# A change to a kernel

A Trainium2 kernel in raw Bass. Each change is traced through the code before it is run; then its result is given, and at the end why.

## The inputs

From the reference program:

~~~python
kernel_name = 'mk_gnn_resnorm_d2_gnn_r32_b40e53'
~~~

The reference program's inputs, by name, type and shape:

~~~text
x: float32 [1250, 512]
src: int32 [20000]
dst: int32 [20000]
edge_attr_32: float32 [20000, 32]
edge_attr_4: float32 [20000, 4]
L0_gnn_W: float32 [512, 512]
L0_gnn_b: float32 [512]
L0_gnn_a: float32 [1024, 1]
L1_gnn_W_pre0: float32 [128, 128]
L1_gnn_b_pre0: float32 [128]
L1_gnn_W_pre1: float32 [128, 128]
L1_gnn_W_nd0: float32 [128, 128]
L1_gnn_b_nd0: float32 [128]
L1_gnn_W_nd1: float32 [128, 128]
L1_gnn_W_g1: float32 [256, 256]
L1_gnn_b_g1: float32 [256]
L1_gnn_W_g2: float32 [256, 256]
L1_gnn_b_g2: float32 [256]
L1_gnn_W_f1: float32 [32, 32]
L1_gnn_W_f2: float32 [32, 512]
L1_gnn_W_s1: float32 [384, 32]
L1_gnn_W_s2: float32 [32, 512]
L1_gnn_W_o0: float32 [128, 128]
L1_gnn_b_o0: float32 [128]
L1_gnn_W_o1: float32 [128, 128]
~~~

## The kernel

This version passes the check below. Parts that the changes do not touch are left out, as marked.

~~~python
import numpy as np
import concourse.bass as bass
from concourse import mybir
from contextlib import ExitStack
F32 = mybir.dt.float32
F32R = mybir.dt.float32r
I32 = mybir.dt.int32
ALU = mybir.AluOpType
ACT = mybir.ActivationFunctionType
AX = mybir.AxisListType
N, D, E = 1250, 512, 20000
MUL, HID, EA, SH = 128, 32, 32, 4
P = 128
# ... lines 14 to 23 stand in the diff
XT = D + 2
TC, ONE = D, D + 1
TW = D + 3 * MUL
R = 4
U = 8
assert NG % U == 0 and U % R == 0
# ... lines 30 to 36 stand in the diff
    with ctx:
        def sb(name, shape, dt=F32, scope=ctx):
            return scope.enter_context(nc.sbuf_tensor(name, shape, dt))
        def sem(name):
            return ctx.enter_context(nc.semaphore(name))
        def after(eng, s_, count):
            if not (isinstance(count, int) and count <= 0):
                eng.wait_ge(s_, count)
        slots_d = nc.dram_tensor("slots_d", [P * NT, ROW], F32, kind="Internal").ap()
        f_d = nc.dram_tensor("f_d", [NG * 2 * ROW, P], F32, kind="Internal").ap()
        xt_d = nc.dram_tensor("xt_d", [NPAD, XT], F32, kind="Internal").ap()
        tab_d = nc.dram_tensor("tab_d", [NPAD, TW], F32, kind="Internal").ap()
        ident = sb("ident", [P, P])
        below = sb("below", [P, P])
        ones = sb("ones", [P, P])
        iota_i = sb("iota_i", [P, P], I32)
        iota = sb("iota", [P, P])
        half = sb("half", [P, 1])
        pcol_i = sb("pcol_i", [P, 1], I32)
        pcol = sb("pcol", [P, 1])
        epsc = sb("epsc", [P, 1])
        W_sb = sb("W_sb", [P, 4, D])
        b_bc = sb("b_bc", [P, D])
# ... lines 60 to 71 left out
        wg2 = sb("wg2", [P, 2, 2 * P])
        ws1 = sb("ws1", [P, 3, HID])
        ws1ab = sb("ws1ab", [P, HID])
        ws1c = sb("ws1c", [P, HID])
# ... lines 76 to 82 stand in the diff
        xt = sb("xt", [P, NB, D])
        s_bc = sb("s_bc", [P, NB, P])
        acc = sb("acc", [P, NB, D + 1])
        x1 = sb("x1", [P, NB, D])
        selfx = xt
        p1h = sb("p1h", [P, NB, 3 * MUL], F32R)
        p1l = sb("p1l", [P, NB, 3 * MUL], F32R)
# ... lines 90 to 98 stand in the diff
        prev = sb("prev", [EP, NB], scope=sorting)
        rowtot = sb("rowtot", [EP, NB], scope=sorting)
        ones10 = sb("ones10", [P, NB], scope=sorting)
        ngf = sb("ngf", [P, NB], scope=sorting)
        ngi = sb("ngi", [P, NB], I32, scope=sorting)
        ngincl = sb("ngincl", [P, NB], scope=sorting)
        start = sb("start", [P, NB], scope=sorting)
        off = sb("off", [P, NB], scope=sorting)
        slot = sb("slot", [EP, EC], scope=sorting)
# ... lines 108 to 114 stand in the diff
        stage_pos = sb("stage_pos", [EP, 2, NS], I32, scope=sorting)
        wa = sb("wa", [P, 4, 2], scope=sorting)
        wa_bc = sb("wa_bc", [P, 2, D], scope=sorting)
        junk = sb("junk", [P, D], scope=sorting)
        score = sb("score", [P, 2, NB], scope=sorting)
        score0 = sb("score0", [P, 2], scope=sorting)
        wf_diag = x1[:, 0, 0:P]
        att = x1[0:EP, 1, :]
        attT = x1[:, 2, 0:4 * EP]
        lf = x1[0:EP, 3, :]
# ... lines 125 to 127 left out
        ps = ctx.enter_context(nc.psum_tensor("ps", [P, 8, 512], F32))
        consts = sem("consts")
        pool_c = sem("pool_c")
        in_e = sem("in_e")
# ... lines 132 to 142 stand in the diff
        sbc_ready = sem("sbc_ready")
        rowtot_ready = sem("rowtot_ready")
        base_ready = sem("base_ready")
        xt_ready = sem("xt_ready")
        xt_out = sem("xt_out")
        vc = sem("vc")
        vn = [0]
        def link(eng, ins):
# ... lines 151 to 245 stand in the diff
        att_ready = sem("att_ready")
        att_turned = sem("att_turned")
        attT_ready = sem("attT_ready")
        hf_ready = sem("hf_ready")
        hf_abs = sem("hf_abs")
        hf_exp = sem("hf_exp")
        hf_ln = sem("hf_ln")
        hf_used = sem("hf_used")
        issue_a = sem("issue_a")
        xs_ready = sem("xs_ready")
# ... lines 256 to 262 stand in the diff
                step(b, b)
            attention()
            for b in range(2, 4):
                step(b, b - 2)
# ... lines 267 to 270 left out
            with eng.Fori(3, NBATCH // 2) as i:
# ... lines 272 to 274 left out
            for q in range(NB - 4, NB):
                embed(q)
        NLOADS = 20
        loads = [0]
# ... lines 279 to 288 stand in the diff
                                           lf.rearrange("p (c n) -> p c n", n=EA), ALU.max, ALU.add).then_inc(hf_used, 1)
                    v.wait_ge(hf_used, b + 1)
                    v.sem_inc(staged, 1)
                def attention():
                    link(v, v.tensor_scalar(cnt[:, :], iota[:, 0:NG], start[:, 1:2], None, ALU.is_ge))
                    for q in range(2, NB):
                        link(v, v.scalar_tensor_tensor(cnt[:, :], iota[:, 0:NG], start[:, q:q + 1], cnt[:, :], ALU.is_ge, ALU.add))
                    link(v, v.tensor_copy(gblk[:, :], cnt[:, :]))
                    v.wait_ge(in_a, 48)
# ... lines 298 to 304 left out
                    v.sem_inc(wa_ready, 1)
                def scores():
                    v.wait_ge(wabc_ready, 2)
                    v.wait_ge(in_x, 32)
# ... lines 309 to 314 left out
                    v.sem_inc(score_ready, 1)
                    v.memset(xrow[:, ONE:ONE + 1], 1.0)
                    v.wait_ge(in_w, 16 * NLOADS)
                    v.tensor_tensor(ws1ab[:, :], ws1[:, 0, :], ws1[:, 1, :], ALU.add)
                    v.tensor_scalar(ws1c[:, :], ws1[:, 2, :], 1.0 / 3.0, None, ALU.mult)
                    v.tensor_scalar(w2[2 * HID:P, 3 * P:D], w2[2 * HID:P, 3 * P:D], 1.0 / 3.0 ** 0.5, None, ALU.mult)
                def embed(q):
                    v.wait_ge(xw_ready, q + 1)
                    after(v, xt_out, q * 16)
                    v.tensor_tensor(xrow[:, 0:D], ps[:, 0, :], b_bc[:, :], ALU.add)
                    v.tensor_scalar(xrow[:, TC:TC + 1], score[:, 1, bass.ds(q, 1)], 1.0, None, ALU.mult).then_inc(xt_ready, 1)
# ... lines 326 to 343 stand in the diff
                    act.wait_ge(att_turned, b + 1)
                    after(act, hf_ready, b)
                    act.activation(attT, ps[:, 5, 0:4 * EP], ACT.Copy).then_inc(attT_ready, 1)
                    act.wait_ge(hf_ready, b + 1)
                    after(act, hf_used, b)
                    act.activation(lf, ps[0:EP, 6, :], ACT.Abs).then_inc(hf_abs, 1)
# ... lines 350 to 352 left out
                    act.activation(lf, lf, ACT.Ln, scale=0.5, bias=half[0:EP, 0:1]).then_inc(hf_ln, 1)
                def attention():
# ... lines 355 to 372 left out
                    act.activation(wa_bc[:, :, :], ps[:, 0:2, :], ACT.Copy).then_inc(wabc_ready, 1)
                def scores():
                    act.wait_ge(sbc_ready, 1)
                    act.activation(s_bc[:, :, :].rearrange("p b n -> p (b n)"),
                                   ps[:, 2:5, :].rearrange("p b n -> p (b n)")[:, 0:NB * P], ACT.Copy).then_inc(sbc_ready, 1)
                def embed(q):
                    after(act, xs_turned, q)
                    act.sem_inc(issue_a, 1)
                    act.activation(xs, xt[:, bass.ds(q, 1), :].rearrange("p b n -> p (b n)"), ACT.Copy).then_inc(xs_ready, 1)
                    act.wait_ge(xs_turned, q + 1)
                    after(act, xw_ready, q)
                    act.activation(xsT, ps[:, 7, :], ACT.Copy).then_inc(xsT_ready, 1)
# ... lines 385 to 390 stand in the diff
                    after(pe, attT_ready, b)
                    for q in range(4):
                        mm = pe.transpose(ps[:, 5, EP * q:EP * q + EP], att[:, P * q:P * q + P], ident[0:EP, 0:EP])
                    mm.then_inc(att_turned, 1)
                    pe.wait_ge(attT_ready, b + 1)
                    after(pe, hf_used, b)
                    for q in range(4):
                        mm = pe.matmul(ps[0:EP, 6, P * q:P * q + P], attT[:, EP * q:EP * q + EP], wf_diag, start=True, stop=True)
# ... lines 399 to 412 left out
                def embed(q):
                    pe.wait_ge(xs_ready, q + 1)
                    after(pe, xsT_ready, q)
                    for c in range(4):
                        mm = pe.transpose(ps[:, 7, P * c:P * c + P], xs[:, P * c:P * c + P], ident[:, :])
# ... lines 418 to 421 left out
                    for c in range(4):
                        mm = pe.matmul(ps[:, 0, :], xsT[:, P * c:P * c + P], W_sb[:, c, :], start=(c == 0), stop=(c == 3))
                    mm.then_inc(xw_ready, 1)
# ... lines 425 to 430 stand in the diff
                sp.wait_ge(xt_out, 16 * NB)
            assert loads[0] == NLOADS, loads[0]
        sd2 = slots_d.rearrange("(p t) w -> p t w", p=P)
        sorting.close()
# ... lines 435 to 478 left out
        with nc.Block() as block:
            @block.sync
            def _(sp):
                def load(g, c, n):
                    if not first(g, U):
                        sp.wait_ge(a_done, g - (U - 1))
                        sp.wait_ge(ft_turned, g - (U - 1))
                    sp.dma_start(ed[:, c, :, :], sd2[:, bass.ds(g * 2, 2), :]).then_inc(ed_in[c], 16)
                def keep_turned(g, c, n):
                    sp.wait_ge(ft_ready, g + 1)
                    sp.dma_start(f_d[bass.ds(g * (2 * ROW), 2 * ROW), :], ft[:, c, :]).then_inc(ft_out[c], 16)
                pipelined(sp, (0, load), (U - 1, keep_turned), ring=U)
                for c in range(U):
                    sp.wait_ge(ft_out[c], NG // U * 16)
            @block.gpsimd
            def _(gp):
                def gather(g, c, n):
                    if not first(g, U):
                        gp.wait_ge(row_done, g - (U - 1))
                        gp.sem_inc(issue1, 1)
                    gp.wait_ge(ed_in[c], n * 16)
                    gp.sem_inc(issue1, 1)
                    for k in range(2):
                        gp.indirect_dma_start(xg[:, c, k, :], None, xt_d[:, :],
                                              bass.IndirectOffsetOnAxis(ap=ed[:, c, k, JD:JD + 1].bitcast(I32), axis=0))\
                          .then_inc(xg_in[c], 16)
                pipelined(gp, (0, gather), ring=U)
            @block.vector
            def _(v):
                def source_scores(g, c, n):
# ... lines 509 to 511 left out
                    for k in range(2):
                        ins = v.scalar_tensor_tensor(junk2[:, k, :], iota[:, :], ed[:, c, k, IL:IL + 1], srow[:, r, :],
                                                     ALU.is_equal, ALU.mult, accum_out=sv[:, r, k:k + 1])
                    ins.then_inc(s_done, 1)
                def add_target(g, c, n):
# ... lines 517 to 519 left out
                    v.tensor_tensor(z[:, r, :], sv[:, r, :], xg[:, c, :, TC], ALU.add).then_inc(z_done, 1)
                def leaky(g, c, n):
                    r = c % R
                    v.wait_ge(z_done, g + 1)
                    v.scalar_tensor_tensor(zl[:, r, :], z[:, r, :], SLOPE, z[:, r, :], ALU.mult, ALU.max).then_inc(zl_done, 1)
                def weighted_rows(g, c, n):
                    r = c % R
                    v.wait_ge(e_done, g + 1)
                    for k in range(2):
                        ins = v.tensor_scalar(aw[:, r, k, :], iota[:, :], ed[:, c, k, IL:IL + 1], ev[:, r, k:k + 1],
                                              ALU.is_equal, ALU.mult)
                    ins.then_inc(a_done, 1)
                def accumulate(g, c, n):
# ... lines 533 to 539 left out
                    v.tensor_tensor(dst_, dst_, ps[:, 2 * u:2 * u + 2, :].rearrange("p b n -> p (b n)")[:, 0:D + 1],
                                    ALU.add).then_inc(acc_done, 1)
                pipelined(v, (0, source_scores), (1, weighted_rows), (0, add_target), (2, accumulate), (0, leaky), ring=U)
            @block.scalar
            def _(act):
                def exponential(g, c, n):
                    r = c % R
                    act.wait_ge(zl_done, g + 1)
                    act.activation(ev[:, r, :], zl[:, r, :], ACT.Exp).then_inc(e_done, 1)
                def block_scores(g, c, n):
                    r = c % R
                    after(act, s_done, g - (R - 1))
                    blk_r = act.value_load(gblk[0:1, bass.ds(g, 1)], min_val=0, max_val=NB - 1)
                    act.activation(srow[:, r, :], s_bc[:, bass.ds(blk_r, 1), :].rearrange("p b n -> p (b n)"), ACT.Copy).then_inc(srow_ready, 1)
                def turned_out(g, c, n):
                    act.wait_ge(ft_turned, g + 1)
                    if not first(g, U):
                        act.wait_ge(ft_out[c], n * 16 - 16)
                    act.activation(ft[:, c, :], psFT, ACT.Copy).then_inc(ft_ready, 1)
                pipelined(act, (0, block_scores), (1, exponential), (1, turned_out), ring=U)
            @block.tensor
            def _(pe):
                def row_sums(g, c, n):
                    r = c % R
                    u = r % 2
                    pe.wait_ge(a_done, g + 1)
                    if not first(g, 2):
                        pe.wait_ge(acc_done, g - 1)
                    for k in range(2):
                        pe.matmul(ps[:, 2 * u, :], aw[:, r, k, :], xg[:, c, k, 0:D], start=(k == 0), stop=(k == 1))
                        mm = pe.matmul(ps[:, 2 * u + 1, 0:1], aw[:, r, k, :], xg[:, c, k, ONE:ONE + 1],
                                       start=(k == 0), stop=(k == 1))
                    mm.then_inc(row_done, 1)
                def turn_features(g, c, n):
                    pe.wait_ge(ed_in[c], n * 16)
                    after(pe, ft_ready, g)
                    pe.transpose(psFT, ed[:, c, :, :].rearrange("p k w -> p (k w)"), ident[:, :]).then_inc(ft_turned, 1)
                pipelined(pe, (0, turn_features), (0, row_sums), ring=U)
# ... lines 578 to 624 left out
        with nc.Block() as block:
            @block.vector
            def _(v):
                def residual(q):
                    v.tensor_scalar(rcp[:, 0, :], acc[:, bass.ds(q * 2, 2), D], 1.0, None, ALU.mult).then_inc(rcp_ready, 1)
# ... lines 630 to 633 left out
                    for k in range(2):
                        ins = v.scalar_tensor_tensor(hb[:, k, :], acc[:, bass.ds(q * 2 + k, 1), 0:D].rearrange("p b n -> p (b n)"),
                                                     rcp[:, 1, k:k + 1], xt[:, bass.ds(q * 2 + k, 1), :].rearrange("p b n -> p (b n)"),
                                                     ALU.mult, ALU.add)
                    ins.then_inc(hb_ready, 1)
                    v.wait_ge(hb_ready, q + 1)
                    v.sem_inc(issue3, 1)
                    for k in range(2):
                        ins = v.bn_stats(stats[:, k, :], hb[:, k, :])
                    ins.then_inc(stats_ready, 1)
                    v.wait_ge(stats_ready, q + 1)
                    v.sem_inc(issue3, 1)
                    for k in range(2):
                        ins = v.bn_aggr(mv[:, k, :], stats[:, k, :])
                    ins.then_inc(mv_ready, 1)
                def norm(q):
# ... lines 650 to 654 left out
                    for k in range(2):
                        ins = v.tensor_scalar(x1c[:, k, :], hb[:, k, :], mv[:, k, 0:1], rstd[:, k:k + 1], ALU.subtract, ALU.mult)
                    ins.then_inc(x1_ready, 1)
                def squares(q):
                    v.wait_ge(xT_ready, q + 1)
                    after(v, n1_ready, q)
                    v.tensor_tensor(sq[:, :, :], xT[:, 1:4, :], xT[:, 1:4, :], ALU.mult).then_inc(sq_ready, 1)
                    v.wait_ge(sq_ready, q * 3 + 1)
                    v.tensor_tensor(sq[:, 0, :], sq[:, 0, :], sq[:, 1, :], ALU.add).then_inc(sq_ready, 1)
                    v.wait_ge(sq_ready, q * 3 + 2)
                    v.tensor_tensor(sq[:, 0, :], sq[:, 0, :], sq[:, 2, :], ALU.add).then_inc(sq_ready, 1)
                def keep_p1(q):
                    two = bass.ds(q * 2, 2)
                    v.wait_ge(pre_ready, q + 1)
                    v.tensor_scalar(p1h[:, two, :], psP1, 1.0, None, ALU.mult).then_inc(p1_split, 1)
                    v.wait_ge(p1_split, q + 1)
                    v.tensor_tensor(p1l[:, two, :], psP1, p1h[:, two, :].bitcast(F32), ALU.subtract).then_inc(p1_kept, 1)
# ... lines 672 to 684 left out
            def _(act):
# ... lines 686 to 702 left out
                def gate_hidden(q):
                    act.wait_ge(u_ready, q + 1)
                    for h in range(2):
                        ins = act.activation(hT[:, h, :], psG[:, GE * h:GE * h + GE], ACT.Silu, bias=bg1[:, h:h + 1])
# ... lines 707 to 710 left out
                def gate_out(q):
                    act.wait_ge(g_ready, q + 1)
                    for h in range(2):
                        ins = act.activation(gT[:, h, :], psG[:, GE * h:GE * h + GE], ACT.Identity, bias=bg2[:, h:h + 1])
# ... lines 715 to 721 left out
            def _(pe):
# ... lines 723 to 768 left out
            def _(sp):
                def row_out(q):
                    sp.wait_ge(row_ready, q + 1)
                    sp.dma_start(tab_d[bass.ds(q * GE, GE), :].rearrange("(k p) w -> p k w", p=P), tabrow[:, :, :]).then_inc(tab_out, 16)
                pairs(sp, (0, row_out))
                sp.wait_ge(tab_out, 16 * (NB // 2))
            @block.gpsimd
            def _(gp):
                def keep_x1(q):
                    gp.wait_ge(x1_ready, q + 1)
                    gp.tensor_copy(x1[:, bass.ds(q * 2, 2), :], x1c[:, :, :]).then_inc(x1_copied, 1)
                pairs(gp, (0, keep_x1))
                gp.wait_ge(hb_ready, NB // 2)
                gp.memset(acc[:, :, :], 0.0)
# ... lines 783 to 823 left out
        with nc.Block() as block:
            @block.sync
            def _(sp):
                def load(g, c, n):
                    if not first(g, U):
                        sp.wait_ge(f_ready, g - (U - 1))
                        sp.wait_ge(oh_sh_ready, g - (U - 1))
                        sp.wait_ge(dot_mul, g - (U - 1))
                    sp.dma_start(ed[:, c, :, :], sd2[:, bass.ds(g * 2, 2), :]).then_inc(ed2[c], 16)
                    turned = f_d[bass.ds(g * (2 * ROW), 2 * ROW), :].rearrange("(k w) e -> k w e", k=2)
                    sp.dma_start(ilb[:, c, :].rearrange("p (k e) -> p k e", k=2), turned[:, IL, :].partition_broadcast(P)).then_inc(ed2[c], 16)
                    for k in range(2):
                        sp.dma_start(hcat[HID * (k + 2):HID * (k + 3), c, :], turned[k, 0:EA, :]).then_inc(ed2[c], 16)
                pipelined(sp, (0, load), ring=U)
            @block.gpsimd
            def _(gp):
                def gather(g, c, n):
                    r = c % R
                    gp.wait_ge(ed2[c], n * 64)
                    gp.sem_inc(issue2, 1)
                    if not first(g, R):
                        gp.wait_ge(msg_ready, g - (R - 1))
                        gp.sem_inc(issue2, 1)
                    for k in range(2):
                        gp.indirect_dma_start(xj[:, r, k, :], None, tab_d[:, :],
                                              bass.IndirectOffsetOnAxis(ap=ed[:, c, k, JD:JD + 1].bitcast(I32), axis=0))\
                          .then_inc(xj_in[c], 16)
                def dots(g, c, n):
                    r, u = c % R, c % 2
                    gp.wait_ge(xj_in[c], n * 32)
                    after(gp, msg_ready, g - 1)
                    gp.tensor_tensor(dot[:, u, :, :, :], xj[:, r, :, P:D].rearrange("p k (m n) -> p k m n", m=3),
                                     ed[:, c, :, IL + 2:IL + 5].unsqueeze(3).to_broadcast([P, 2, 3, P]), ALU.mult).then_inc(dot_mul, 1)
                    gp.wait_ge(dot_mul, g + 1)
                    gp.tensor_tensor(dot[:, u, :, 0, :], dot[:, u, :, 0, :], dot[:, u, :, 1, :], ALU.add).then_inc(dot_add, 1)
                    gp.wait_ge(dot_add, g + 1)
                    gp.tensor_tensor(dot[:, u, :, 0, :], dot[:, u, :, 0, :], dot[:, u, :, 2, :], ALU.add).then_inc(dot_ready, 1)
                pipelined(gp, (0, gather), (2, dots), ring=U)
            @block.tensor
            def _(pe):
# ... lines 864 to 908 left out
                def factors(g, c, n):
# ... lines 910 to 913 left out
                    for q in range(4):
                        rows = slice(HID * q, HID * q + HID)
# ... lines 916 to 919 left out
            def _(act):
                def scaled_rows(*which):
                    def step(g, c, n):
# ... lines 923 to 925 left out
                        for k, m in which:
                            ins = act.activation(ohs[:, u, k, m, :], oh[:, u, k, :], ACT.Copy, scale=ed[:, c, k, IL + 1 + m:IL + 2 + m])
                        if which[-1] == (1, 3):
                            ins.then_inc(oh_sh_ready, 1)
# ... lines 930 to 934 left out
                def log_part(g, c, n):
# ... lines 936 to 941 left out
                    act.activation(lx[:, :], lx[:, :], ACT.Ln, scale=0.5, bias=half[0:2 * HID, 0:1]).then_inc(ln_done, 1)
                def node_part(g, c, n):
# ... lines 944 to 946 left out
                    act.activation(P0c[:, u, :], P0[:, bass.ds(blk_r, 1), :].rearrange("p b n -> p (b n)"), ACT.Copy).then_inc(p0c_ready, 1)
                def factor_out(g, c, n):
                    act.wait_ge(f_ready, g + 1)
                    after(act, w_done, g)
                    for k in range(2):
                        ins = act.activation(S_sb[:, k, :], psS[:, k, :], ACT.Copy)
                    ins.then_inc(s_copied, 1)
# ... lines 954 to 957 left out
            def _(v):
                def products(g, c, n):
# ... lines 960 to 963 left out
                    v.tensor_tensor(prod[:, :, :], psB, xj[:, r, :, D:TW], ALU.mult).then_inc(prod_ready, 1)
                def softplus(g, c, n):
                    v.wait_ge(ln_done, g + 1)
                    v.scalar_tensor_tensor(hcat[0:2 * HID, c, :], psH, 0.0, lx[:, :], ALU.max, ALU.add).then_inc(sp_done, 1)
                def weights(g, c, n):
                    v.wait_ge(s_copied, g + 1)
                    v.tensor_tensor(psF, S_sb[:, :, :], psF, ALU.mult).then_inc(w_done, 1)
                def messages(g, c, n):
# ... lines 972 to 981 left out
                    v.tensor_tensor(mm_sb[:, u, :, D + P:D + 2 * P], psF[:, :, 3 * P:D], dot[:, u, :, 0, :], ALU.mult).then_inc(msg_ready, 1)
                def accumulate(g, c, n):
# ... lines 984 to 987 left out
                    v.tensor_tensor(dst_, dst_, psA, ALU.add).then_inc(acc2_done, 1)
                def one_hot(g, c, n):
# ... lines 990 to 993 left out
                    for k in range(2):
                        v.tensor_scalar(oh[:, u, k, :], iota[:, :], ed[:, c, k, IL:IL + 1], None, ALU.is_equal)
                        ins = v.tensor_scalar(ohs[:, u, k, 0, :], iota[:, :], ed[:, c, k, IL:IL + 1], ed[:, c, k, IL + 1:IL + 2],
                                              ALU.is_equal, ALU.mult)
                    ins.then_inc(oh_ready, 1)
                def turned_one_hot(g, c, n):
# ... lines 1000 to 1002 left out
                    v.tensor_scalar(ohT[:, u, :], ilb[:, c, :], pcol[:, 0:1], None, ALU.is_equal).then_inc(ohT_ready, 1)
# ... lines 1004 to 1027 left out
        with nc.Block() as block:
            @block.vector
            def _(v):
                def residuals(q):
# ... lines 1032 to 1035 left out
                    v.tensor_scalar(hb[:, :, P:D], x1[:, two, P:D], 2.0, None, ALU.mult).then_inc(ores_ready, 1)
                def add_layer(q):
# ... lines 1038 to 1040 left out
                    for k in range(2):
                        rows = hb[:, k, P:D].rearrange("p (n m) -> p n m", m=3)
                        ins = v.tensor_tensor(rows, rows, psO[:, k, P:D].rearrange("p (m n) -> p n m", m=3), ALU.add)
                    ins.then_inc(oh_done, 1)
                    v.wait_ge(oh_done, q + 1)
                    v.sem_inc(issue3, 1)
                    for k in range(2):
                        ins = v.bn_stats(stats[:, k, :], hb[:, k, :])
                    ins.then_inc(ostats_ready, 1)
                    v.wait_ge(ostats_ready, q + 1)
                    v.sem_inc(issue3, 1)
                    for k in range(2):
                        ins = v.bn_aggr(mv[:, k, :], stats[:, k, :])
                    ins.then_inc(omv_ready, 1)
                def norm(q):
# ... lines 1056 to 1059 left out
                    for k in range(2):
                        ins = v.tensor_scalar(outrow[:, k, :], hb[:, k, :], mv[:, k, 0:1], rstd[:, k:k + 1], ALU.subtract, ALU.mult)
                    ins.then_inc(orow_ready, 1)
                pairs(v, (0, residuals), (0, add_layer), (0, norm))
            @block.scalar
            def _(act):
                def sums_out(q):
                    act.wait_ge(oaT_ready, q + 1)
                    act.activation(yT[:, :, :], psY, ACT.Copy).then_inc(oT_ready, 1)
                def deviation(q):
                    act.wait_ge(omv_ready, q + 1)
                    act.activation(sd_[:, :], mv[:, :, 1], ACT.Sqrt, bias=epsc[:, 0:1]).then_inc(osd_ready, 1)
                act.preload_act_table_set("sqrt_and_others")
                pairs(act, (0, sums_out), (1, deviation))
            @block.gpsimd
            def _(gp):
                def with_self(q):
                    two = bass.ds(q * 2, 2)
                    after(gp, oaT_ready, q)
                    gp.tensor_tensor(ya[:, :, :], acc[:, two, 0:D], selfx[:, two, :], ALU.add).then_inc(oa_ready, 1)
                pairs(gp, (0, with_self))
            @block.tensor
            def _(pe):
                def turn_sums(q):
                    pe.wait_ge(oa_ready, q + 1)
                    after(pe, oT_ready, q)
                    for k in range(2):
                        for c in range(4):
                            mm = pe.transpose(psY[:, k, P * c:P * c + P], ya[:, k, P * c:P * c + P], ident[:, :])
                    mm.then_inc(oaT_ready, 1)
                def layer(q):
                    pe.wait_ge(oT_ready, q + 1)
                    after(pe, oh_done, q)
                    for k in range(2):
                        for c in range(4):
                            mm = pe.matmul(psO[:, k, P * c:P * c + P], yT[:, k, P * c:P * c + P],
                                           (wo1 if c else wo0)[:, :], start=True, stop=True)
                    mm.then_inc(ow_ready, 1)
                pairs(pe, (0, turn_sums), (0, layer))
            @block.sync
            def _(sp):
                def row_out(q):
                    sp.wait_ge(orow_ready, q + 1)
                    sp.dma_start(out[bass.ds(q * GE, GE), :].rearrange("(k p) w -> p k w", p=P), outrow[:, :, :]).then_inc(out_done, 16)
                pairs(sp, (0, row_out))
                sp.wait_ge(out_done, 16 * (NB // 2))
def kernel(x, src, dst, edge_attr_32, edge_attr_4, L0_gnn_W, L0_gnn_b, L0_gnn_a, L1_gnn_W_pre0, L1_gnn_b_pre0,
           L1_gnn_W_pre1, L1_gnn_W_nd0, L1_gnn_b_nd0, L1_gnn_W_nd1, L1_gnn_W_g1, L1_gnn_b_g1, L1_gnn_W_g2,
           L1_gnn_b_g2, L1_gnn_W_f1, L1_gnn_W_f2, L1_gnn_W_s1, L1_gnn_W_s2, L1_gnn_W_o0, L1_gnn_b_o0, L1_gnn_W_o1):
    import concourse.bacc as bacc
# ... lines 1110 to 1116 stand in the diff
              "b_nd0": L1_gnn_b_nd0, "W_nd1": L1_gnn_W_nd1, "W_g1": L1_gnn_W_g1, "b_g1": L1_gnn_b_g1,
              "W_g2": L1_gnn_W_g2, "b_g2": L1_gnn_b_g2, "W_f1": L1_gnn_W_f1, "W_f2": L1_gnn_W_f2,
              "W_s1": L1_gnn_W_s1, "W_s2": L1_gnn_W_s2, "W_o0": L1_gnn_W_o0, "b_o0": L1_gnn_b_o0, "W_o1": L1_gnn_W_o1}
    arrays = {n: np.ascontiguousarray(v) for n, v in arrays.items()}
    args = [nc.dram_tensor(n, v.shape, mybir.dt.from_np(v.dtype), kind="ExternalInput").ap() for n, v in arrays.items()]
    o = nc.dram_tensor("out", [NPAD, D], F32, kind="ExternalOutput").ap()
    build(nc, *args, o)
    r = run(nc, [arrays], core_ids=[0])
    return r.results[0]["out"][:N]
~~~

## The check

Each version is built for the chip and then run in the instruction-level simulator with its race detector on. The run must end, and the outputs must be finite and agree with the reference within bounds. A version can fail by a data race, a semaphore race, a deadlock, NaN or inf, wrong values, a read of memory that it has not written, or a refusal by the build. The simulator fills memory that was never written with NaN and refuses most reads of bytes that still belong to an earlier tile.

## Change 1, to the kernel above

~~~diff
--- before.py
+++ after.py
@@ -14,10 +14,11 @@
 NB = -(-N // P)
 NPAD = NB * P
 LASTN = N - (NB - 1) * P
-EP = 125
-EC = E // EP
+EP = P
+EC = -(-E // EP)
+EPAD = EP * EC - E
 GE = 2 * P
-NG = (E + NB * (GE - 1)) // GE
+NG = (E + EPAD + NB * (GE - 1)) // GE
 NT = 2 * NG
 ROW = EA + SH + 2
 IL, JD = EA, EA + SH + 1
@@ -30,7 +31,9 @@
 SLOPE = 0.1
 EPS = 1e-5
 NS = 16
-assert NS * EA == 512 and EC % (2 * NS) == 0
+ECP = -(-EC // (2 * NS)) * (2 * NS)
+LASTC = NS - (ECP - EC)
+assert NS * EA == 512 and ECP - EC < NS
 def build(nc, x, src, dst, edge_rows, W, b, a, W_pre0, b_pre0, W_pre1, W_nd0, b_nd0, W_nd1, W_g1, b_g1,
           W_g2, b_g2, W_f1, W_f2, W_s1, W_s2, W_o0, b_o0, W_o1, out):
     ctx = ExitStack()
@@ -76,7 +79,7 @@
         w2 = sb("w2", [P, D])
         gblk = sb("gblk", [P, NG], I32)
         ring = sb("ring", [P, max(R * 2 * TW, U * 2 * XT)])
-        er = ring[0:EP, 0:EC * ROW].rearrange("p (c w) -> p c w", w=ROW)
+        er = ring[0:EP, 0:ECP * ROW].rearrange("p (c w) -> p c w", w=ROW)
         xg = ring[:, 0:U * 2 * XT].rearrange("p (r k w) -> p r k w", r=U, k=2)
         xj = ring[:, 0:R * 2 * TW].rearrange("p (r k w) -> p r k w", r=R, k=2)
         ed = sb("ed", [P, U, 2, ROW])
@@ -90,9 +93,9 @@
         P0 = sb("P0", [P, NB, HID])
         sorting = ExitStack()
         a_bc = sb("a_bc", [P, 2, D], scope=sorting)
-        si = sb("si", [EP, 2, EC], I32, scope=sorting)
+        si = sb("si", [EP, 2, ECP], I32, scope=sorting)
         blk_i = sb("blk_i", [EP, EC], I32, scope=sorting)
-        loc_i = sb("loc_i", [EP, EC], I32, scope=sorting)
+        loc_i = sb("loc_i", [EP, ECP], I32, scope=sorting)
         blk = sb("blk", [EP, EC], scope=sorting)
         oh10 = sb("oh10", [EP, NB, EC], scope=sorting)
         inc = sb("inc", [EP, NB, EC], scope=sorting)
@@ -108,7 +111,7 @@
         slot_i = sb("slot_i", [EP, EC], I32, scope=sorting)
         slot_t = sb("slot_t", [EP, EC], I32, scope=sorting)
         slot_p = sb("slot_p", [EP, EC], I32, scope=sorting)
-        rowpos = sb("rowpos", [EP, EC], I32, scope=sorting)
+        rowpos = sb("rowpos", [EP, ECP], I32, scope=sorting)
         cnt = sb("cnt", [P, NG], scope=sorting)
         fill = sb("fill", [P, 22, ROW], scope=sorting)
         stage = sb("stage", [EP, 2, NS, ROW], scope=sorting)
@@ -132,11 +135,13 @@
         in_x = sem("in_x")
         in_a = sem("in_a")
         in_w = sem("in_w")
-        in_er = sem("in_er")
+        in_er = [sem("in_er0"), sem("in_er1")]
         in_f = sem("in_f")
         wf_cleared = sem("wf_cleared")
         fill_ready = sem("fill_ready")
         filled = sem("filled")
+        in_d = sem("in_d")
+        tails = sem("tails")
         wa_ready = sem("wa_ready")
         wabc_ready = sem("wabc_ready")
         score_ready = sem("score_ready")
@@ -151,95 +156,6 @@
             vn[0] += 1
             ins.then_inc(vc, 1)
             eng.wait_ge(vc, vn[0])
-        with nc.Block() as block:
-            @block.sync
-            def _(sp):
-                sp.dma_start(si[:, 0, :], src.rearrange("(p c) -> p c", p=EP)).then_inc(in_e, 16)
-                sp.dma_start(si[:, 1, :], dst.rearrange("(p c) -> p c", p=EP)).then_inc(in_e, 16)
-                sp.dma_start(er, edge_rows.rearrange("(p c) w -> p c w", p=EP)).then_inc(in_er, 16)
-                sp.wait_ge(fill_ready, 1)
-                sd = slots_d.rearrange("(p t) w -> p t w", p=P)
-                for c in range(NT // 22):
-                    sp.dma_start(sd[:, 22 * c:22 * c + 22, :], fill[:, :, :]).then_inc(filled, 16)
-                sp.wait_ge(consts, 1)
-                sp.dma_start(xt[:, 0:NB - 1, :], x[0:(NB - 1) * P, :].rearrange("(b p) n -> p b n", p=P)).then_inc(in_x, 16)
-                sp.dma_start(xt[0:LASTN, NB - 1, :], x[(NB - 1) * P:N, :]).then_inc(in_x, 16)
-                sp.wait_ge(filled, 16 * (NT // 22))
-            @block.scalar
-            def _(act):
-                act.dma_start(W_sb[:, :, :], W.rearrange("(c p) n -> p c n", p=P)).then_inc(in_a, 16)
-                act.dma_start(a_bc[:, :, :].rearrange("p c n -> p (c n)"), a.rearrange("n o -> (o n)").partition_broadcast(P)).then_inc(in_a, 16)
-                act.dma_start(b_bc[:, :], b.partition_broadcast(P)).then_inc(in_a, 16)
-                act.wait_ge(wf_cleared, 1)
-                for q in range(4):
-                    act.dma_start(wf_diag[EA * q:EA * q + EA, HID * q:HID * q + HID], W_f1).then_inc(in_f, 16)
-                act.preload_act_table_set("natural_log_exp_and_others")
-            @block.gpsimd
-            def _(g):
-                g.memset(wf_diag, 0.0).then_inc(wf_cleared, 1)
-                g.memset(xt[:, NB - 1, :], 0.0).then_inc(consts, 1)
-                g.iota(iota_i[:, :], [[1, P]], base=0, channel_multiplier=0).then_inc(pool_c, 1)
-                g.iota(pcol_i[:, :], [[0, 1]], base=0, channel_multiplier=1).then_inc(pool_c, 1)
-                g.memset(ident[:, :], 0.0).then_inc(pool_c, 1)
-                g.memset(ones[:, :], 1.0).then_inc(pool_c, 1)
-                g.memset(fill[:, :, :], 0.0).then_inc(pool_c, 1)
-                g.wait_ge(pool_c, 5)
-                g.tensor_copy(iota[:, :], iota_i[:, :]).then_inc(pool_c, 1)
-                g.tensor_copy(pcol[:, :], pcol_i[:, :]).then_inc(pool_c, 1)
-                g.affine_select(out=ident[:, :], in_=ident[:, :], compare_op=ALU.not_equal, fill=1.0, base=0,
-                                pattern=[[-1, P]], channel_multiplier=1).then_inc(pool_c, 1)
-                g.affine_select(out=below[:, :], in_=ones[:, :], compare_op=ALU.is_gt, fill=0.0, base=0,
-                                pattern=[[1, P]], channel_multiplier=-1).then_inc(pool_c, 1)
-                g.memset(fill[:, :, IL], -1.0).then_inc(fill_ready, 1)
-                g.memset(half[:, :], 0.5).then_inc(pool_c, 1)
-                g.memset(epsc[:, :], EPS).then_inc(pool_c, 1)
-                g.memset(ones10[:, :], 1.0).then_inc(pool_c, 1)
-                g.memset(acc[:, :, :], 0.0).then_inc(pool_c, 1)
-                g.wait_ge(pool_c, 13)
-                g.affine_select(out=acc[:, NB - 1, D:D + 1], in_=acc[:, NB - 1, D:D + 1], compare_op=ALU.is_gt, fill=1.0,
-                                base=LASTN, pattern=[[0, 1]], channel_multiplier=-1).then_inc(pool_c, 1)
-            @block.vector
-            def _(v):
-                v.wait_ge(in_e, 32)
-                link(v, v.tensor_scalar(blk_i[:, :], si[:, 0, :], 7, None, ALU.arith_shift_right))
-                link(v, v.tensor_scalar(loc_i[:, :], si[:, 0, :], P - 1, None, ALU.bitwise_and))
-                link(v, v.tensor_copy(blk[:, :], blk_i[:, :]))
-                for q in range(NB):
-                    ins = v.tensor_scalar(oh10[:, q, :], blk[:, :], float(q), None, ALU.is_equal)
-                link(v, ins)
-                v.wait_ge(pool_c, 14)
-                link(v, v.tensor_tensor_scan(inc[:, :, :].rearrange("p b c -> p (b c)"),
-                                             ones[0:EP, 0:1].to_broadcast([EP, NB * EC]),
-                                             oh10[:, :, :].rearrange("p b c -> p (b c)"), 0.0, ALU.mult, ALU.add))
-                link(v, v.memset(prev[:, 0:1], 0.0))
-                link(v, v.tensor_copy(prev[:, 1:NB], inc[:, 0:NB - 1, EC - 1]))
-                link(v, v.tensor_tensor(rowtot[:, :], inc[:, :, EC - 1], prev[:, :], ALU.subtract))
-                v.sem_inc(rowtot_ready, 1)
-                v.wait_ge(base_ready, 1)
-                link(v, v.tensor_scalar(ngi[:, :], ps[:, 5, 0:NB], float(GE - 1), None, ALU.add))
-                link(v, v.tensor_scalar(ngi[:, :], ngi[:, :], 8, None, ALU.arith_shift_right))
-                link(v, v.tensor_copy(ngf[:, :], ngi[:, :]))
-                link(v, v.tensor_tensor_scan(ngincl[:, :], ones10[:, :], ngf[:, :], 0.0, ALU.mult, ALU.add))
-                link(v, v.tensor_tensor(start[:, :], ngincl[:, :], ngf[:, :], ALU.subtract))
-                link(v, v.tensor_scalar(off[:, :], start[:, :], float(GE), -1.0, ALU.mult, ALU.add))
-                link(v, v.tensor_tensor(off[0:EP, :], off[0:EP, :], ps[0:EP, 6, 0:NB], ALU.add))
-                link(v, v.tensor_tensor(off[0:EP, :], off[0:EP, :], prev[:, :], ALU.subtract))
-                link(v, v.tensor_tensor(inc[:, :, :], inc[:, :, :], off[0:EP, :].unsqueeze(2).to_broadcast([EP, NB, EC]), ALU.add))
-                link(v, v.tensor_tensor(inc[:, :, :], inc[:, :, :], oh10[:, :, :], ALU.mult))
-                link(v, v.tensor_reduce(slot[:, :], inc[:, :, :].rearrange("p b c -> p c b"), AX.X, ALU.add))
-                link(v, v.tensor_copy(slot_i[:, :], slot[:, :]))
-                link(v, v.tensor_scalar(slot_t[:, :], slot_i[:, :], 7, None, ALU.arith_shift_right))
-                link(v, v.tensor_scalar(slot_p[:, :], slot_i[:, :], P - 1, None, ALU.bitwise_and))
-                link(v, v.scalar_tensor_tensor(rowpos[:, :], slot_p[:, :], float(NT), slot_t[:, :], ALU.mult, ALU.add))
-                v.wait_ge(in_er, 16)
-                v.tensor_copy(er[:, :, IL], loc_i[:, :])
-                link(v, v.tensor_copy(er[:, :, JD].bitcast(I32), si[:, 1, :]))
-            @block.tensor
-            def _(pe):
-                pe.wait_ge(pool_c, 14)
-                pe.wait_ge(rowtot_ready, 1)
-                pe.matmul(ps[:, 5, 0:NB], ones[0:EP, :], rowtot[:, :], start=True, stop=True)
-                pe.matmul(ps[0:EP, 6, 0:NB], below[0:EP, 0:EP], rowtot[:, :], start=True, stop=True).then_inc(base_ready, 1)
         staged = sem("staged")
         issue = sem("issue")
         scattered = [sem("scattered0"), sem("scattered1")]
@@ -256,7 +172,7 @@
         xs_turned = sem("xs_turned")
         xsT_ready = sem("xsT_ready")
         xw_ready = sem("xw_ready")
-        NBATCH = EC // NS
+        NBATCH = ECP // NS
         assert NBATCH == NB
         def batches(eng, step, attention, scores, embed):
             for b in range(2):
@@ -279,10 +195,50 @@
         with nc.Block() as block:
             @block.vector
             def _(v):
+                v.wait_ge(in_e, 16)
+                link(v, v.tensor_scalar(blk_i[:, :], si[:, 0, 0:EC], 7, None, ALU.arith_shift_right))
+                link(v, v.tensor_scalar(loc_i[:, 0:EC], si[:, 0, 0:EC], P - 1, None, ALU.bitwise_and))
+                link(v, v.tensor_copy(blk[:, :], blk_i[:, :]))
+                for q in range(NB):
+                    ins = v.tensor_scalar(oh10[:, q, :], blk[:, :], float(q), None, ALU.is_equal)
+                link(v, ins)
+                v.wait_ge(pool_c, 14)
+                link(v, v.tensor_tensor_scan(inc[:, :, :].rearrange("p b c -> p (b c)"),
+                                             ones[0:EP, 0:1].to_broadcast([EP, NB * EC]),
+                                             oh10[:, :, :].rearrange("p b c -> p (b c)"), 0.0, ALU.mult, ALU.add))
+                link(v, v.memset(prev[:, 0:1], 0.0))
+                link(v, v.tensor_copy(prev[:, 1:NB], inc[:, 0:NB - 1, EC - 1]))
+                link(v, v.tensor_tensor(rowtot[:, :], inc[:, :, EC - 1], prev[:, :], ALU.subtract))
+                v.sem_inc(rowtot_ready, 1)
+                v.wait_ge(base_ready, 1)
+                link(v, v.tensor_scalar(ngi[:, :], ps[:, 5, 0:NB], float(GE - 1), None, ALU.add))
+                link(v, v.tensor_scalar(ngi[:, :], ngi[:, :], 8, None, ALU.arith_shift_right))
+                link(v, v.tensor_copy(ngf[:, :], ngi[:, :]))
+                link(v, v.tensor_tensor_scan(ngincl[:, :], ones10[:, :], ngf[:, :], 0.0, ALU.mult, ALU.add))
+                link(v, v.tensor_tensor(start[:, :], ngincl[:, :], ngf[:, :], ALU.subtract))
+                link(v, v.tensor_scalar(off[:, :], start[:, :], float(GE), -1.0, ALU.mult, ALU.add))
+                link(v, v.tensor_tensor(off[0:EP, :], off[0:EP, :], ps[0:EP, 6, 0:NB], ALU.add))
+                link(v, v.tensor_tensor(off[0:EP, :], off[0:EP, :], prev[:, :], ALU.subtract))
+                for q in range(NB):
+                    ins = v.scalar_tensor_tensor(inc[:, q, :], inc[:, q, :], off[0:EP, q:q + 1], oh10[:, q, :], ALU.add, ALU.mult)
+                link(v, ins)
+                link(v, v.tensor_reduce(slot[:, :], inc[:, :, :].rearrange("p b c -> p c b"), AX.X, ALU.add))
+                link(v, v.tensor_copy(slot_i[:, :], slot[:, :]))
+                link(v, v.tensor_scalar(slot_t[:, :], slot_i[:, :], 7, None, ALU.arith_shift_right))
+                link(v, v.tensor_scalar(slot_p[:, :], slot_i[:, :], P - 1, None, ALU.bitwise_and))
+                link(v, v.scalar_tensor_tensor(rowpos[:, 0:EC], slot_p[:, :], float(NT), slot_t[:, :], ALU.mult, ALU.add))
                 def rows(b, h):
                     cols = bass.ds(b * NS, NS)
+                    if isinstance(b, int) and b == 0:
+                        v.wait_ge(in_d, 16)
+                        v.wait_ge(in_er[0], 16)
+                        v.wait_ge(tails, 1)
+                    if isinstance(b, int) and b == 2:
+                        v.wait_ge(in_er[1], 16)
                     after(v, scattered[h], (b - h) * (8 * NS))
-                    v.tensor_scalar(stage[:, h, :, EA:ROW].bitcast(I32), er[:, cols, EA:ROW].bitcast(I32), 0, None, ALU.bitwise_or)
+                    v.tensor_copy(stage[:, h, :, IL], loc_i[:, cols])
+                    v.tensor_copy(stage[:, h, :, JD].bitcast(I32), si[:, 1, cols])
+                    v.tensor_copy(stage[:, h, :, IL + 1:IL + 1 + SH], er[:, cols, IL + 1:IL + 1 + SH])
                     v.tensor_copy(stage_pos[:, h, :], rowpos[:, cols])
                     v.wait_ge(hf_ln, b + 1)
                     v.scalar_tensor_tensor(stage[:, h, :, 0:EA], ps[0:EP, 6, :].rearrange("p (c n) -> p c n", n=EA), 0.0,
@@ -326,18 +282,59 @@
                 batches(v, rows, attention, scores, embed)
             @block.gpsimd
             def _(g):
-                with g.Fori(0, EC // (2 * NS)) as i:
+                g.memset(wf_diag, 0.0).then_inc(wf_cleared, 1)
+                g.memset(xt[:, NB - 1, :], 0.0).then_inc(consts, 1)
+                g.iota(iota_i[:, :], [[1, P]], base=0, channel_multiplier=0).then_inc(pool_c, 1)
+                g.iota(pcol_i[:, :], [[0, 1]], base=0, channel_multiplier=1).then_inc(pool_c, 1)
+                g.memset(ident[:, :], 0.0).then_inc(pool_c, 1)
+                g.memset(ones[:, :], 1.0).then_inc(pool_c, 1)
+                g.memset(fill[:, :, :], 0.0).then_inc(pool_c, 1)
+                g.wait_ge(pool_c, 5)
+                g.tensor_copy(iota[:, :], iota_i[:, :]).then_inc(pool_c, 1)
+                g.tensor_copy(pcol[:, :], pcol_i[:, :]).then_inc(pool_c, 1)
+                g.affine_select(out=ident[:, :], in_=ident[:, :], compare_op=ALU.not_equal, fill=1.0, base=0,
+                                pattern=[[-1, P]], channel_multiplier=1).then_inc(pool_c, 1)
+                g.affine_select(out=below[:, :], in_=ones[:, :], compare_op=ALU.is_gt, fill=0.0, base=0,
+                                pattern=[[1, P]], channel_multiplier=-1).then_inc(pool_c, 1)
+                g.memset(fill[:, :, IL], -1.0).then_inc(fill_ready, 1)
+                g.memset(half[:, :], 0.5).then_inc(pool_c, 1)
+                g.memset(er[:, EC:ECP, :], 0.0)
+                g.memset(rowpos[:, EC:ECP], 0)
+                g.memset(loc_i[:, EC:ECP], 0)
+                g.memset(si[:, 1, EC:ECP], 0).then_inc(tails, 1)
+                g.memset(epsc[:, :], EPS).then_inc(pool_c, 1)
+                g.memset(ones10[:, :], 1.0).then_inc(pool_c, 1)
+                g.memset(acc[:, :, :], 0.0).then_inc(pool_c, 1)
+                g.wait_ge(pool_c, 13)
+                g.affine_select(out=acc[:, NB - 1, D:D + 1], in_=acc[:, NB - 1, D:D + 1], compare_op=ALU.is_gt, fill=1.0,
+                                base=LASTN, pattern=[[0, 1]], channel_multiplier=-1).then_inc(pool_c, 1)
+                g.wait_ge(filled, 16 * (NT // 22))
+                def scatter(b, h, columns):
+                    g.wait_ge(staged, b + 1)
+                    g.sem_inc(issue, 1)
+                    for k in range(columns):
+                        g.indirect_dma_start(slots_d[:, :], bass.IndirectOffsetOnAxis(ap=stage_pos[:, h, k:k + 1], axis=0),
+                                             stage[:, h, k, :], None).then_inc(scattered[h], 16)
+                with g.Fori(0, NBATCH // 2 - 1) as i:
                     for h in range(2):
-                        g.wait_ge(staged, i * 2 + (h + 1))
-                        g.sem_inc(issue, 1)
-                        for k in range(NS):
-                            g.indirect_dma_start(slots_d[:, :], bass.IndirectOffsetOnAxis(ap=stage_pos[:, h, k:k + 1], axis=0),
-                                                 stage[:, h, k, :], None).then_inc(scattered[h], 16)
+                        scatter(i * 2 + h, h, NS)
+                scatter(NBATCH - 2, 0, NS)
+                scatter(NBATCH - 1, 1, LASTC)
                 for h in range(2):
-                    g.wait_ge(scattered[h], 16 * NS * (EC // (2 * NS)))
+                    g.wait_ge(scattered[h], 16 * (EC - LASTC + NS) // 2 if h == 0 else 16 * ((EC - LASTC - NS) // 2 + LASTC))
             @block.scalar
             def _(act):
+                act.wait_ge(wf_cleared, 1)
+                for q in range(4):
+                    act.dma_start(wf_diag[EA * q:EA * q + EA, HID * q:HID * q + HID], W_f1).then_inc(in_f, 16)
+                act.preload_act_table_set("natural_log_exp_and_others")
                 def hidden_f(b, h):
+                    if isinstance(b, int) and b == 0:
+                        act.wait_ge(in_er[0], 16)
+                        act.wait_ge(tails, 1)
+                        act.wait_ge(pool_c, 14)
+                    if isinstance(b, int) and b == 2:
+                        act.wait_ge(in_er[1], 16)
                     after(act, att_turned, b)
                     act.sem_inc(issue_a, 1)
                     act.activation(att.rearrange("p (c n) -> p c n", n=EA), er[:, bass.ds(b * NS, NS), 0:EA], ACT.Copy).then_inc(att_ready, 1)
@@ -385,6 +382,10 @@
                 batches(act, hidden_f, attention, scores, embed)
             @block.tensor
             def _(pe):
+                pe.wait_ge(pool_c, 14)
+                pe.wait_ge(rowtot_ready, 1)
+                pe.matmul(ps[:, 5, 0:NB], ones[0:EP, :], rowtot[:, :], start=True, stop=True)
+                pe.matmul(ps[0:EP, 6, 0:NB], below[0:EP, 0:EP], rowtot[:, :], start=True, stop=True).then_inc(base_ready, 1)
                 pe.wait_ge(in_f, 64)
                 def hidden_f(b, h):
                     pe.wait_ge(att_ready, b + 1)
@@ -425,6 +426,22 @@
                 batches(pe, hidden_f, attention, scores, embed)
             @block.sync
             def _(sp):
+                si_cols = slice(0, EC)
+                sp.dma_start(si[:, 0, si_cols], src.rearrange("(p c) -> p c", p=EP)).then_inc(in_e, 16)
+                sp.dma_start(si[:, 1, si_cols], dst.rearrange("(p c) -> p c", p=EP)).then_inc(in_d, 16)
+                rows = edge_rows.rearrange("(p c) w -> p c w", p=EP)
+                sp.dma_start(er[:, 0:2 * NS, :], rows[:, 0:2 * NS, :]).then_inc(in_er[0], 16)
+                sp.wait_ge(fill_ready, 1)
+                sd = slots_d.rearrange("(p t) w -> p t w", p=P)
+                for c in range(NT // 22):
+                    sp.dma_start(sd[:, 22 * c:22 * c + 22, :], fill[:, :, :]).then_inc(filled, 16)
+                sp.dma_start(er[:, 2 * NS:EC, :], rows[:, 2 * NS:EC, :]).then_inc(in_er[1], 16)
+                sp.dma_start(W_sb[:, :, :], W.rearrange("(c p) n -> p c n", p=P)).then_inc(in_a, 16)
+                sp.dma_start(a_bc[:, :, :].rearrange("p c n -> p (c n)"), a.rearrange("n o -> (o n)").partition_broadcast(P)).then_inc(in_a, 16)
+                sp.dma_start(b_bc[:, :], b.partition_broadcast(P)).then_inc(in_a, 16)
+                sp.wait_ge(consts, 1)
+                sp.dma_start(xt[:, 0:NB - 1, :], x[0:(NB - 1) * P, :].rearrange("(b p) n -> p b n", p=P)).then_inc(in_x, 16)
+                sp.dma_start(xt[0:LASTN, NB - 1, :], x[(NB - 1) * P:N, :]).then_inc(in_x, 16)
                 with sp.Fori(0, NB) as q:
                     sp.wait_ge(xt_ready, q + 1)
                     sp.dma_start(xt_d[bass.ds(q * P, P), :], xrow).then_inc(xt_out, 16)
@@ -1110,7 +1127,10 @@
     from concourse.bass_utils import run_bass_kernel_spmd as run
     nc = bacc.Bacc("TRN2", target_bir_lowering=False, num_devices=1)
     ea, es = np.asarray(edge_attr_32), np.asarray(edge_attr_4)
-    blank = np.zeros((E, 1), ea.dtype)
+    ea, es = np.pad(ea, ((0, EPAD), (0, 0))), np.pad(es, ((0, EPAD), (0, 0)))
+    src = np.pad(np.asarray(src), (0, EPAD), constant_values=NPAD - 1)
+    dst = np.pad(np.asarray(dst), (0, EPAD))
+    blank = np.zeros((E + EPAD, 1), ea.dtype)
     edge_rows = np.concatenate([ea, blank, es, blank], axis=1)
     arrays = {"x": x, "src": src, "dst": dst, "edge_rows": edge_rows, "W": L0_gnn_W, "b": L0_gnn_b, "a": L0_gnn_a,
               "W_pre0": L1_gnn_W_pre0, "b_pre0": L1_gnn_b_pre0, "W_pre1": L1_gnn_W_pre1, "W_nd0": L1_gnn_W_nd0,
~~~

### Trace

1. The hunks in order.
- Constants: EP 125→128, EC→157, EPAD=96, NG recomputed.
- ECP=160 and LASTC=13, with a new assert.
- `er` is ECP wide; `si`, `loc_i` and `rowpos` are widened.
- `in_er` becomes a pair; `in_d` and `tails` are new semaphores.
- The whole first `nc.Block()` is removed (sync, scalar, gpsimd, vector, tensor).
- Its vector part moves to the head of the second block; `rows` stages from `loc_i`, `si` and `er` directly.
- Its gpsimd part moves in with tail memsets; the scatter loop is peeled.
- The `wf_diag` loads move in on scalar, with waits in `hidden_f`.
- The two base matmuls (PSUM banks 5 and 6) move in on tensor.
- All input loads move to sync.
- The host pads edges with source 1279 and target 0.

2. Shapes. ceil(20000/128)=157 and 128·157=20096, so EPAD=96. NG=(20096+2550)//256=88, NT=176 and 176/22=8, so the fill loop is exact and NG%8=0. ECP=160, LASTC=16−3=13, NBATCH=10=NB. `er` takes 160·38=6080 of the ring's max(7168, 8224)=8224 columns. `attT` is 4·128=512 columns of `x1[:, 2, ...]`, which fits D=512. Each transpose goes to `ps[:, 5, 128q:128q+128]`, 512 columns, exactly one bank. `ident[0:EP, 0:EP]` is now the whole tile. Shapes hold.

3. Padding edges: do they spoil real rows? Source 1279 gives block 9, row 127, beyond LASTN=98. The result is cut with `[:N]`, and x there is zeroed by `g.memset(xt[:, NB - 1, :], 0.0)`, so the row stays out of the result. Target 0 names a valid table row.

4. Scatter counts. Fori(0,4) covers b=0..7, then b=8 with 16 columns and b=9 with 13. For h=0, five batches of 16 columns give 80·16=1280; the wait is 16·160//2=1280. For h=1, 64+13=77 columns give 1232; the wait is 16·(64+13)=1232. On vector, `after(v, scattered[h], (b - h) * (8 * NS))` asks 256 at b=2 and 1024 at b=9, both met by whole earlier batches (16 and 64 columns). Columns 157..159 are staged but never scattered. These counts agree.

5. Unwritten tails. `stage` reads `loc_i`, `si[:, 1]`, `er` and `rowpos` up to column 160. gpsimd memsets columns 157..159 of each, the last with `.then_inc(tails, 1)`. Vector waits `tails` at b=0, as does scalar before reading `er`. The memset columns for `er` are the same partitions as later ones, and no other core's bytes are read by gpsimd here. Columns 0..156 come from the DMAs under `in_d`, `in_er[0]` (columns 0..31, batches 0 and 1) and `in_er[1]` (from batch 2). `er[:, :, IL]` is no longer written on chip, but the new staging takes IL from `loc_i` and JD from `si`. Each byte has a writer.

6. Counts on the moved constants. `pool_c`: 5 before the first wait; 7 after two copies, 9 after the selects, 10 half, 11 epsc, 12 ones10, 13 acc, 14 the last select. Waits for 5, 13 and 14 are reachable. `in_e` now has one DMA and a wait of 16. `filled` reaches 128 and gpsimd waits for it before any scatter, so zero fill precedes the rows in DRAM. `in_a` gets 48, and the vector wait for 48 stands. Scalar waits `wf_cleared` before loading `wf_diag`; tensor waits `in_f` 64. No cycle: `rowtot_ready` needs vector and gpsimd only, and `base_ready` needs tensor only.

7. The `inc` rewrite: per q, `(inc + off[q]) * oh10`, the same algebra as the removed add and multiply; the q slices are disjoint and the last is linked. Vector completion before `tensor_reduce` rests on the link on the last instruction of an in-order queue.

8. The removed block boundary. What did it order? Previously the base matmuls and vector's reads of banks 5 and 6 were in an earlier block than the `hidden_f` transposes. Now one tensor stream holds
`pe.matmul(ps[:, 5, 0:NB], ones[0:EP, :], rowtot[:, :], ...)`, `pe.matmul(ps[0:EP, 6, 0:NB], ...).then_inc(base_ready, 1)`, then `pe.wait_ge(in_f, 64)`, then `hidden_f(0, 0)`:
`pe.wait_ge(att_ready, b + 1)`, `after(pe, attT_ready, b)`, `pe.transpose(ps[:, 5, EP * q:EP * q + EP], ...)`.
At b=0 `after` emits nothing. Vector meanwhile passes `base_ready` and reads `ps[:, 5, 0:NB]` for `ngi`, then, several links later, `ps[0:EP, 6, 0:NB]` for `off`.

9. Is the transpose held until those reads end? Its waits are `in_f` (DMAs behind `wf_cleared`) and `att_ready`≥1. Scalar's first `att` activation waits `in_er[0]` 16, `tails` 1 and `pool_c` 14, then does `after(act, att_turned, 0)`, which is empty. `pool_c` and `tails` come from gpsimd, `in_er[0]` from sync. None follows vector's reads. Vector's `vc` is waited on by vector alone in the printed lines, and neither printed `hidden_f` has another wait ahead of the first transposes. Nothing orders the transposes of b=0 after the read of bank 5, columns 0..9.

10. Bank 6 likewise. The `hidden_f(0)` matmul into `ps[0:EP, 6, 0:128]` waits `attT_ready` 1 (scalar, after `att_turned`) and `after(pe, hf_used, 0)`, empty. Vector's `off` read comes after six further linked instructions past `base_ready`, so this is unordered too. In time it is also near certain to overlap: `att` can be ready soon after `pool_c` 14, while `rowtot` needs a scan of 1570 elements after the same `pool_c` 14, so tensor goes from the base matmuls nearly straight into the transposes. The Trainium skill's PSUM page says two engines on one bank and quadrant at once raise a collision, and that hardware does not arbitrate.

11. Remaining places. `xt` block 9 is cleared before its load through `consts`. `acc` and `x1` regions keep their users. No other fault shows.

12. Weighing: the counts, tails and padding close. The missing order between vector's reads of banks 5 and 6 and tensor's first `hidden_f` writes exists on every schedule and concerns the same bytes. Wrong slot positions could follow from it, but the race should be met first. Forecast: a data race in PSUM.

Verdict before the run: it fails with a data race (chance of passing: 4 in 100).

### Result

The version failed with a data race.

~~~text
PsumBankConflict: PSUM bank conflict (core 0): DVE READ(ps) and the earlier PE WRITE(ps) both use PSUM bank 5, partitions 0-31, and nothing orders them: the earlier instruction is PE instruction #6 and engine DVE is only synchronized with PE instructions through #2.
Prior Instruction I-876 :  PE Matmult out=[dt.float32@ps_set+2944:[[4096, 128], [1, 128]]] in=[dt.float32@ident_set:[[128, 128], [1, 128]], dt.float32@x1_set+896:[[5120, 128], [1, 128]]] start_tensor_calc=True stop_tensor_calc=True is_transpose=True tile_size=(128, 128) tile_position=(0, 0)  update:S[att_turned]++1
Current Instruction I-81 : DVE TensorScalarPtr wait:S[base_ready]>=1 out=[dt.int32@ngi_set:[[10, 128], [1, 10]]] in=[dt.float32@ps_set+2560:[[4096, 128], [1, 10]], 255] op0=AluOpType.add reverse0=False op1=AluOpType.bypass reverse1=False apply_transpose=False is_tensor_scalar_addr=False is_scalar_tensor_tensor=False is_tensor_tensor_scan=False negate_second_output=False  update:S[vc]++1
~~~

## Trying a fix

Steps 8 to 10 found it: DVE I-81 reads bank 5 for `ngi`; PE #6, I-876, is the q=3 transpose, while DVE knows PE only through #2. A repair that keeps banks 5 and 6 must hold `hidden_f(0)` until the later `off` read of bank 6 completes, which covers both banks.

~~~diff
--- before.py
+++ after.py
@@ -219,4 +219,5 @@
                 link(v, v.tensor_scalar(off[:, :], start[:, :], float(GE), -1.0, ALU.mult, ALU.add))
                 link(v, v.tensor_tensor(off[0:EP, :], off[0:EP, :], ps[0:EP, 6, 0:NB], ALU.add))
+                v.sem_inc(rowtot_ready, 1)
                 link(v, v.tensor_tensor(off[0:EP, :], off[0:EP, :], prev[:, :], ALU.subtract))
                 for q in range(NB):
@@ -387,4 +388,5 @@
                 pe.matmul(ps[:, 5, 0:NB], ones[0:EP, :], rowtot[:, :], start=True, stop=True)
                 pe.matmul(ps[0:EP, 6, 0:NB], below[0:EP, 0:EP], rowtot[:, :], start=True, stop=True).then_inc(base_ready, 1)
+                pe.wait_ge(rowtot_ready, 2)
                 pe.wait_ge(in_f, 64)
                 def hidden_f(b, h):
~~~

`link` waits for the `off` read before the second increment of `rowtot_ready`, and the bank 5 read is linked earlier, so the transposes and matmuls of batch 0 follow both. The second increment comes after `base_ready`, hence after tensor's first wait, so the counts do not race. Vector needs only the base matmuls to get there, so no cycle forms. The remaining risk is a second fault from the merged blocks, likely in left-out lines. Chance of passing: 85 in 100.

The patched version passed the check.

The run confirms that the order closes the conflict, in the simulator only; it was not run on a chip. The patch cures the fault. Bank 5's first transposes now also wait for bank 6's read. The try's "must hold" is stricter than needed for bank 5: its transposes need only follow the `ngi` read, and a separate wait before the first matmuls into bank 6 could follow the `off` read; that form was not run. "Vector needs only the base matmuls to get there" is false: vector first waits `in_e` 16 and `pool_c` 14. Neither of these depends on tensor, so its finding of no cycle stands. The risk named in left-out lines was a guess.

## Why change 1 failed

The rule comes from the PSUM page of the Trainium skill: two engines may not use one bank and quadrant at once, and hardware does not arbitrate. Before the change both base matmuls and both reads stood in an earlier `nc.Block()`, whose end likely separated them from `hidden_f`.

A chip can be harmed (not run): where the two accesses overlap in time the page gives error 1004 and mostly wrong reads, and a q=0 transpose that lands before the read overwrites columns 0..9, which hold the edge totals per block.

The trace in hindsight. The forecast was right. Step 8 found the lost block boundary and step 9 decided it. The result bears out step 9: nothing orders the bank 5 read and the transposes, and in the simulator's run the transposes came first.

Step 6 is false in "`rowtot_ready` needs vector and gpsimd only": vector first waits `in_e` 16, raised by a sync DMA. It is also false in "`base_ready` needs tensor only": tensor waits `pool_c` 14 and `rowtot_ready` 1. Its finding of no cycle stands. Step 1 is false in "All input loads move to sync": the `W_f1` loads into `wf_diag` stay on scalar, as the same list says. Step 5's "Columns 0..156 come from the DMAs" holds for `si` and `er` only; vector computes those columns of `loc_i` and `rowpos`, so its finding that each byte has a writer stands. Step 5 is also false in "`er[:, :, IL]` is no longer written on chip": `g.memset(er[:, EC:ECP, :], 0.0)` writes its tail columns, though the printed staging does not read them. Step 6's "zero fill" is inexact, since `g.memset(fill[:, :, IL], -1.0)` sets one column to -1; the order it names stands.

The second fault, bank 6 in step 10, is not in the message. The patched version orders it as well, since tensor's second wait on `rowtot_ready` follows that read; no run tested it alone.

To carry over. When two blocks are merged, list every PSUM bank and quadrant used in both and check that accesses by different engines, reads as well as writes, are ordered between the earlier part and the later part, above all where a helper such as `after` emits no wait on trip 0.
